# A change to a kernel

A Trainium2 kernel in raw Bass. Each change is traced through the code before it is run; then its result is given, and at the end why.

## The inputs

From the reference program:

~~~python
kernel_name = 'mk_prb_d1_jaxref_r2_1632b0'
~~~

The reference program's inputs, by name, type and shape:

~~~text
L0_attn_x: float32 [8, 1024, 512]
L0_attn_wq: float32 [512, 16, 32]
L0_attn_wk: float32 [512, 16, 32]
L0_attn_wv: float32 [512, 16, 32]
L0_attn_wo: float32 [512, 512]
L0_attn_omega: float32 [128, 32]
L0_attn_ln1_g: float32 [512]
L0_attn_ln1_b: float32 [512]
L0_attn_w1: float32 [512, 2048]
L0_attn_b1: float32 [2048]
L0_attn_w2: float32 [2048, 512]
L0_attn_b2: float32 [512]
L0_attn_ln2_g: float32 [512]
L0_attn_ln2_b: float32 [512]
L0_ffn_W_r: float32 [512, 512]
L0_ffn_W_k: float32 [512, 512]
L0_ffn_W_v: float32 [512, 512]
L0_ffn_mu_r: float32 [512]
L0_ffn_mu_k: float32 [512]
~~~

## The kernel

This version passes the check below. Parts that the changes do not touch are left out, as marked.

~~~python
import concourse.bass as bass
from concourse import mybir
from collections import namedtuple
from contextlib import ExitStack, nullcontext
FP32 = mybir.dt.float32
FP32R = mybir.dt.float32r
ALU = mybir.AluOpType
ACT = mybir.ActivationFunctionType
AX = mybir.AxisListType
P = 128
D = 512
H = 16
KD = D // H
M = 128
FF = 2048
NC = D // P
HC = P // KD
FC = FF // P
KW = KD + 2
TG = 2
GT = TG * P
W = D
KB = 1024
SBUF_START, SBUF_END = 16512, 229344
ATTEND = (("wk_hi", 8192), ("wk_lo", 8192), ("wr_hi", 8192), ("wr_lo", 8192), ("mix0_hi", 4096), ("mix0_lo", 4096),
# ... lines 26 to 33 left out
ATTEND_LATE = (("sq", 128), ("top", 128), ("below", 128), ("den", 128), ("rden", 128), ("mask", 32), ("n1_stats", 64),
               ("n1_mv", 32), ("n1_base", 32), ("n1_negmean", 32), ("n1_power", 32), ("n1_rstd", 32), ("n1_shift", 32),
               ("gain", 2048), ("offset", 2048), ("y_turned", 4096))
FFN_ALONE = (("hid0", 2048), ("hid1", 2048), ("bias2", 2048), ("gain2", 2048), ("offset2", 2048), ("bias1", 64),
             ("n2_stats", 64), ("n2_base", 32), ("n2_negmean", 32), ("n2_power", 32), ("n2_rstd", 32), ("n2_shift", 32))
FFN_LATE = (("t3_2_lo", 1024), ("t3_3_hi", 1024), ("t3_3_lo", 1024), ("t3_4_hi", 1024),
            ("t3_4_lo", 1024), ("t3_5_hi", 1024), ("t3_5_lo", 1024), ("t3_6_hi", 1024), ("t3_6_lo", 1024),
            ("t3_7_lo", 1024), ("hs", 2048))
FFN_OVER = (("wa0_hi", "wk_hi", 0), ("wa0_lo", "wk_hi", 4096), ("wb0_hi", "wk_hi", 8192), ("wb0_lo", "wk_hi", 12288),
# ... lines 43 to 58 left out
KEYS_OVER = (("wk_hi", "wk_hi", 0), ("wk_lo", "wk_lo", 0), ("wq_hi", "wr_hi", 0), ("wq_lo", "wr_lo", 0),
# ... lines 60 to 65 left out
             ("e0", "kvz_hi", 0), ("e1", "pT_late", 0), ("kv_sum0", "mix1_hi", 0), ("kv_sum1", "mix1_hi", 2048),
             ("v_sum0", "mix1_lo", 0), ("v_sum1", "mix1_lo", 2048), ("omegaT", "omegaT", 0), ("ident", "ident", 0))
SHARED = (("wk_hi", (P, NC, D), FP32R), ("wk_lo", (P, NC, D), FP32R), ("wr_hi", (P, NC, D), FP32R),
          ("wr_lo", (P, NC, D), FP32R), ("wv_hi", (P, NC, D), FP32R), ("wv_lo", (P, NC, D), FP32R),
          ("wo_hi", (P, NC, D), FP32R), ("wo_lo", (P, NC, D), FP32R), ("mix0_hi", (P, NC, GT), FP32R),
          ("mix0_lo", (P, NC, GT), FP32R), ("qT", (P, NC, GT), FP32),
          ("xTf", (P, NC, 1 + GT), FP32), ("mu", (P, 2, NC), FP32), ("diff", (P, NC, GT), FP32),
          ("mixed", (P, NC, GT), FP32), ("sq_all", (P, 32, TG, H), FP32), ("gate", (P, TG, D), FP32),
          ("xb", (P, TG, D), FP32), ("y", (P, TG, D), FP32), ("omegaT", (P, M), FP32),
          ("ident", (P, P), FP32))
KEYS_LATE = (("z_sum", 8192), ("z_all", 8192), ("kv_out", 2176), ("fold_rows", 128), ("z_turned", 2048), ("z_rows", 256), ("floor", 512), ("om4", 512),
             ("sq", 128), ("top", 128), ("below", 128), ("n0_stats", 64), ("n0_mv", 32), ("n0_base", 32),
             ("n0_negmean", 32), ("n0_power", 32), ("n0_rstd", 32), ("n0_shift", 32))
USCALE = float(KD) ** -0.25
FLOOR = 1e-6 * float(M) ** 0.5
EPS0, EPS1 = 1e-5, 1e-6
TERMS = ((0, 0), (0, 1), (1, 0))
class Scope:
    def __init__(self, nc, name, places=None, shared=()):
        self.nc, self.name, self.places, self.shared, self.sems = nc, name, places, shared, []
    def sbuf_tensor(self, name, shape, dt):
        if name in self.shared:
            return nullcontext(self.shared[name])
        if self.places is None:
            return self.nc.sbuf_tensor(self.name + name, shape, dt)
        return nullcontext(self.nc.alloc_sbuf_tensor_at(self.name + name, shape, dt, offset=self.places[name]))
    def psum_tensor(self, name, shape, dt):
        return self.nc.psum_tensor(self.name + name, shape, dt)
    def sem(self, name):
        self.sems.append(self.nc.alloc_semaphore(self.name + name))
        return self.sems[-1]
def end_of(nc, *scopes):
    nc.all_engine_barrier()
    nc.clear_and_free_semaphores([s for scope in scopes for s in scope.sems])
    nc.all_engine_barrier()
Early = namedtuple("Early", "scope q_loaded x_loaded mu_loaded carried diff_ready mix_full mix_hi mix_ready sums_stored")
Programs = namedtuple("Programs", "sync gpsimd scalar vector tensor scope")
def lay_out(at, *tensors):
    places = {}
    for name, size in tensors:
        places[name] = at
        at += size
    assert at <= SBUF_END
    return places, at
def tile_of(cols, t):
    return cols.rearrange("p (n t) -> p t n", t=TG)[:, t]
def load_turned(sp, dst, src, loaded):
    for b in range(HC):
        sp.dma_start(dst[b * KD:(b + 1) * KD, :, :].rearrange("p c (a n) -> p c a n", a=HC),
                     src.rearrange("(a i) (c b) n -> b i c a n", a=HC, b=HC)[b]).then_inc(loaded, 16)
class Bank:
    def __init__(self, mem, ctx, name):
        self.t = ctx.enter_context(mem.psum_tensor(name, [P, W], FP32))
        self.full = mem.sem(name + "_full")
        self.free = mem.sem(name + "_free")
BankAt = namedtuple("BankAt", "t")
class Pair:
    def __init__(self, mem, ctx, name, shape):
        self.hi = ctx.enter_context(mem.sbuf_tensor(name + "_hi", shape, FP32R))
        self.lo = ctx.enter_context(mem.sbuf_tensor(name + "_lo", shape, FP32R))
    def __getitem__(self, key):
        return (self.hi[key], self.lo[key])
def f32(ap):
    return ap.bitcast(FP32)
def wait(eng, sem, value):
    if isinstance(value, int) and value <= 0:
        return
    eng.wait_ge(sem, value)
def wait_alone(eng, sem, value, passed):
    wait(eng, sem, value)
    eng.sem_inc(passed, 1)
def product(pe, out, stationary, moving, start, stop):
    for n, (a, b) in enumerate(TERMS):
        last = pe.matmul(out, stationary[a], moving[b], start=start and n == 0,
                         stop=stop and n == len(TERMS) - 1)
    return last
def halves(bank):
    return bank.t[:, :].rearrange("p (a n) -> p a n", a=2)
def by_half(bank):
    return bank[:, :].rearrange("p (a n) -> p a n", a=2)
def by_head(bank):
    return bank[:, :].rearrange("p (h k) -> p h k", h=H)
def by_group(dram):
    return dram.rearrange("(g t p) d -> g p t d", t=TG, p=P)
def by_pairs(dram):
    return dram.rearrange("(g p t) d -> g p t d", t=TG, p=P)
def row_on_all(vector, n):
    return vector.rearrange("(a n) -> a n", a=1).broadcast_to([P, n])
def make_identity(pool, ident, made):
    pool.memset(ident[:, :], 0.0).then_inc(made, 1)
    pool.wait_ge(made, 1)
    pool.affine_select(out=ident[:, :], in_=ident[:, :], compare_op=ALU.not_equal, fill=1.0, base=0,
                       pattern=[[-1, P]], channel_multiplier=1).then_inc(made, 1)
def split_weights(mem, ctx, name, weights, stages, banks=(), ident=None):
    loaded = [mem.sem(f"{name}_loaded{s}") for s in range(len(stages))]
    turned_full = mem.sem(name + "_turned")
    rounded = mem.sem(name + "_rounded")
    done = mem.sem(name + "_split")
    ns = len(stages)
    steps, through, fills = [], [], 0
    for n, (_, dst, turned) in enumerate(weights):
        if turned:
            for m in range(TG):
                cols = tuple(d[:, :, m * P:(m + 1) * P] for d in dst)
                bank = banks[fills % len(banks)].t[:, :].rearrange("p (c n) -> p c n", c=NC)
                steps.append((n, bank, cols, fills, m))
                fills += 1
        else:
            steps.append((n, stages[n % ns], dst, None, None))
        through.append(len(steps))
    every = range(len(weights))
    def load(sp, part=every):
        for n in part:
            src = weights[n][0]
            if n >= ns:
                sp.wait_ge(done, through[n - ns])
            sp.dma_start(stages[n % ns], src).then_inc(loaded[n % ns], 16)
    def turn(pe, at):
        for k, (n, _, _, fill, m) in enumerate(steps):
            if k not in at:
                continue
            pe.wait_ge(loaded[n % ns], 16 * (n // ns + 1))
            if fill >= len(banks):
                pe.wait_ge(done, k - len(banks) + 1)
            for c in range(NC):
                last = pe.transpose(banks[fill % len(banks)].t[:, c * P:(c + 1) * P],
                                    stages[n % ns][:, m, c * P:(c + 1) * P], ident[:, :])
            last.then_inc(turned_full, 1)
    def hi(act, part=every, at=range(len(steps))):
        for k, (n, src, dst, fill, _) in enumerate(steps):
            if n not in part or k not in at:
                continue
            if fill is None:
                act.wait_ge(loaded[n % ns], 16 * (n // ns + 1))
            else:
                act.wait_ge(turned_full, fill + 1)
            act.activation(dst[0], src, ACT.Copy).then_inc(rounded, 1)
    def lo(dve, part=every, at=range(len(steps))):
        for k, (n, src, dst, _, _) in enumerate(steps):
            if n not in part or k not in at:
                continue
            dve.wait_ge(rounded, k + 1)
            dve.tensor_tensor(dst[1], src, f32(dst[0]), ALU.subtract).then_inc(done, 1)
    return load, turn, hi, lo, done, through
class Norm:
    def __init__(self, mem, ctx, name, eps):
        def sb(n, shape):
            return ctx.enter_context(mem.sbuf_tensor(f"{name}_{n}", shape, FP32))
# ... lines 214 to 225 left out
    def init(self, pool):
        pool.memset(self.power[:, :], -0.5).then_inc(self.root, 1)
    def reduce(self, dve, g, tiles):
        c, n = self.chain, 6
        for t in range(TG):
            dve.bn_stats(self.stats[:, t, :], tiles[t]).then_inc(c, 1)
        for t in range(TG):
            wait_alone(dve, c, g * n + 1 + t, self.passed)
            dve.bn_aggr(self.mv[:, t, :], self.stats[:, t, :]).then_inc(c, 1)
        dve.wait_ge(c, g * n + 4)
        dve.tensor_scalar(self.base[:, :], self.mv[:, :, 1], self.eps, None, ALU.add).then_inc(c, 1)
        dve.tensor_scalar(self.negmean[:, :], self.mv[:, :, 0], -1.0, None, ALU.mult).then_inc(c, 1)
    def invert(self, pool, g):
        pool.wait_ge(self.chain, g * 6 + 6)
        pool.wait_ge(self.root, g + 1)
        pool.tensor_tensor(self.rstd[:, :], self.base[:, :], self.power[:, :], ALU.pow).then_inc(self.root, 1)
        pool.wait_ge(self.root, g + 2)
        pool.tensor_tensor(self.shift[:, :], self.negmean[:, :], self.rstd[:, :], ALU.mult).then_inc(self.ready, 1)
PE_KEYS_END = (("keys", "k", 0, -1), ("keys", "k", 1, -1), ("keys", "kv", 0, -3), ("keys", "proj", 0, -2),
               ("keys", "q", 0, -1), ("keys", "q", 1, -1), ("keys", "proj", 1, -2), ("keys", "fold", 0, -3),
               ("keys", "v", 0, -1), ("keys", "v", 1, -1), ("next", "turn", 0, 0), ("keys", "kv", 0, -2),
               ("keys", "proj", 0, -1), ("next", "turn", 1, 0), ("next", "turn", 2, 0), ("next", "turn", 3, 0),
               ("next", "turn", 4, 0), ("next", "turn", 5, 0), ("keys", "fold", 0, -2), ("keys", "proj", 1, -1),
               ("next", "turn", 6, 0), ("next", "turn", 7, 0), ("next", "turn", 8, 0), ("next", "turn", 9, 0),
               ("next", "turn", 10, 0), ("next", "turn", 11, 0), ("keys", "kv", 0, -1), ("keys", "fold", 0, -1))
DVE_KEYS_END = (("keys", "v_sum", 1, -2), ("keys", "sq_q", 0, -2), ("keys", "sq_q", 1, -2), ("keys", "turn_k", 0, -1),
                ("keys", "turn_k", 1, -1), ("keys", "kv", 0, -3), ("keys", "top", 0, -2), ("keys", "sq", 0, -1),
                ("keys", "z", 0, -3), ("keys", "turn_q", 0, -1), ("keys", "top", 1, -2), ("keys", "sq", 1, -1),
                ("keys", "turn_q", 1, -1), ("keys", "sq_q", 0, -1), ("keys", "sq_q", 1, -1), ("next", "first", 0, 0),
                ("keys", "kv", 0, -2), ("keys", "top", 0, -1), ("next", "lo", 0, 0), ("next", "lo", 1, 0),
                ("next", "lo", 2, 0), ("keys", "z", 0, -2), ("next", "mixed", 0, 0), ("keys", "top", 1, -1),
                ("keys", "v_sum", 0, -1), ("keys", "v_sum", 1, -1), ("next", "lo", 3, 0), ("next", "lo", 4, 0),
                ("next", "lo", 5, 0), ("next", "lo", 6, 0), ("next", "lo", 7, 0), ("next", "lo", 8, 0),
                ("next", "lo", 9, 0), ("next", "lo", 10, 0), ("next", "lo", 11, 0), ("keys", "kv", 0, -1),
                ("keys", "z", 0, -1), ("next", "lo", 12, 0), ("next", "lo", 13, 0))
ACT_KEYS_END = (("keys", "k", 0, -1), ("keys", "k", 1, -1), ("keys", "exp", 0, -2), ("keys", "exp", 1, -2),
                ("keys", "exp", 2, -2), ("keys", "exp", 3, -2), ("keys", "q", 0, -1), ("keys", "q", 1, -1),
                ("keys", "exp", 4, -2), ("keys", "exp", 5, -2), ("keys", "exp", 6, -2), ("keys", "exp", 7, -2),
                ("keys", "fold", 0, -3), ("keys", "v_out", 0, -1), ("keys", "v_out", 1, -1), ("next", "hi", 0, 0),
                ("next", "hi", 1, 0), ("next", "hi", 2, 0), ("keys", "exp", 0, -1), ("keys", "exp", 1, -1),
                ("keys", "exp", 2, -1), ("keys", "exp", 3, -1), ("next", "hi", 3, 0), ("next", "hi", 4, 0),
                ("next", "hi", 5, 0), ("keys", "fold", 0, -2), ("next", "mix", 0, 0), ("keys", "exp", 4, -1),
                ("keys", "exp", 5, -1), ("keys", "exp", 6, -1), ("keys", "exp", 7, -1), ("next", "hi", 6, 0),
                ("next", "hi", 7, 0), ("next", "hi", 8, 0), ("next", "hi", 9, 0), ("next", "hi", 10, 0),
                ("next", "hi", 11, 0), ("next", "hi", 12, 0), ("keys", "fold", 0, -1), ("next", "hi", 13, 0))
POOL_KEYS_END = (("keys", "z", 0, -2), ("keys", "z", 1, -2), ("keys", "z", 2, -2), ("keys", "z", 3, -2),
                 ("keys", "z", 4, -2), ("keys", "z", 5, -2), ("keys", "z", 6, -2), ("keys", "z", 7, -2),
                 ("next", "diff", 0, 0), ("keys", "z", 0, -1), ("keys", "z", 1, -1), ("keys", "z", 2, -1),
                 ("keys", "z", 3, -1), ("next", "mix", 0, 0), ("keys", "z", 4, -1), ("keys", "z", 5, -1),
                 ("keys", "z", 6, -1), ("keys", "z", 7, -1))
SP_KEYS_END = (("next", "w", 0, 0), ("next", "w", 1, 0), ("next", "w", 2, 0), ("keys", "u", 0, -2),
               ("keys", "kt_out", 0, -1), ("keys", "kt_in", 0, -1), ("keys", "sums", 0, -3), ("keys", "u", 0, -1),
               ("next", "x", 0, 0), ("next", "mu", 0, 0), ("next", "w", 3, 0), ("next", "w", 4, 0),
               ("keys", "sums", 0, -2), ("next", "w", 5, 0), ("next", "w", 6, 0), ("next", "q", 0, 0),
               ("next", "w", 7, 0), ("keys", "sums", 0, -1))
def keys_pass(nc, places, shared, early, wo, w_r, w_k, w_v, mu_r, mu_k, x, wq, wk, wv, omega, xn_d, xT_d, xt_d, kt_d, u_d, kv_d, n_batches, groups_per_batch):
    G = n_batches * groups_per_batch
    GB = groups_per_batch
    x_g, xn_g = by_pairs(x), by_pairs(xn_d)
    mem = Scope(nc, "keys_", places, {name: shared[name] for name in ("omegaT", "ident", "sq_all")})
    ctx = ExitStack()
    with ctx:
        def sb(name, shape, dt=FP32):
            return ctx.enter_context(mem.sbuf_tensor(name, shape, dt))
        def sem(name):
            return mem.sem(name)
        w = {n: Pair(mem, ctx, "w" + n, [P, NC, D]) for n in "qkv"}
        omT = sb("omegaT", [P, M])
        ident = sb("ident", [P, P])
        om4 = sb("om4", [P, HC * KD])
        xin = sb("xin", [P, TG, D])
        xn = sb("xn", [P, TG, D])
        xT = [Pair(mem, ctx, f"xT{n}", [P, NC, GT]) for n in range(2)]
        xT_whole = [sb(f"xT_whole{n}", [P, NC, GT]) for n in range(2)]
        xn_turned = sb("xn_turned", [P, H, KD, TG])
        uk_turned = sb("uk_turned", [P, H, KD, TG])
# ... lines 302 to 322 left out
        norm = Norm(mem, ctx, "n0", EPS0)
        w_next = {n: (shared[f"w{n}_hi"], shared[f"w{n}_lo"]) for n in ("k", "r", "v", "o")}
        qT_next, mix_next = shared["qT"], (shared["mix0_hi"], shared["mix0_lo"])
        xT_next, mu_next = shared["xTf"], shared["mu"]
        diff_next, mixed_next = shared["diff"], shared["mixed"]
        ring = [ctx.enter_context(mem.psum_tensor(f"ring{n}", [P, W], FP32)) for n in range(3)]
        sums = ctx.enter_context(mem.psum_tensor("sums", [P, W], FP32))
# ... lines 330 to 335 left out
        x_loaded, xn_ready, xn_stored = sem("x_loaded"), sem("xn_ready"), sem("xn_stored")
        first_turned, x_split = sem("first_turned"), sem("x_split")
        x_turned, xt_stored, xt_loaded = sem("x_turned"), sem("xt_stored"), [sem(f"xt_loaded{n}") for n in range(2)]
        k_turned, kt_stored, k_loaded = sem("k_turned"), sem("kt_stored"), [sem(f"k_loaded{n}") for n in range(2)]
# ... lines 340 to 345 left out
        xT_hi, u_turned, u_stored, q_sq_ready = sem("xT_hi"), sem("u_turned"), sem("u_stored"), sem("q_sq_ready")
        xT_stored = sem("xT_stored")
        sq_ready = [sem(f"sq_ready{t}") for t in range(TG)]
        top_ready, below_ready = sem("top_ready"), sem("below_ready")
        e_ready = [sem(f"e_ready{t}") for t in range(TG)]
        z_added = [sem(f"z_added{t}") for t in range(TG)]
        z_moved, z_reduced = sem("z_moved"), sem("z_reduced")
        sums_stored = early.sums_stored
        flat = [e[t][:, :, :].rearrange("p c (a n) -> p (c a) n", a=1) for t in range(TG)]
        stages = [flat[n // 2][:, n % 2 * TG:n % 2 * TG + TG, :] for n in range(2 * TG)]
        stages += [pk_in for pk_in in (z_sum[:, 0:TG, :], z_sum[:, TG:NC, :])]
        halves_of = []
        for n, src in (("k", wk), ("q", wq), ("v", wv)):
            view = src.rearrange("(c p) h k -> p c (h k)", p=P)
            for c in range(0, NC, TG):
                halves_of.append((view[:, c:c + TG, :], w[n][:, c:c + TG, :], False))
        load_w, _, hi_w, lo_w, w_split, _ = split_weights(mem, ctx, "w1", halves_of, stages)
        n_w = len(halves_of)
        next_stages = [shared[name] for name in ("gate", "xb", "y")]
        next_banks = [BankAt(bank) for bank in ring]
        next_halves = []
        for n, src in (("k", w_k), ("r", w_r), ("v", w_v), ("o", wo)):
            view = src.rearrange("(c p) n -> p c n", p=P)
            for c in range(0, NC, TG):
                if n == "o":
                    next_halves.append((view[:, c:c + TG, :], [d[:, c:c + TG, :] for d in w_next[n]], False))
                else:
                    next_halves.append((view[:, c:c + TG, :], [d[:, :, c * P:(c + TG) * P] for d in w_next[n]], True))
        load_next, turn_next, hi_next, lo_next, next_split, next_through = split_weights(
            mem, ctx, "w2", next_halves, [stage[:, :, :] for stage in next_stages], next_banks, ident)
        def matrix(n):
            return range(n * n_w // 3, (n + 1) * n_w // 3)
        def pieces(g):
            return range(NC) if g == G - 1 else range((g + 1) % GB, (g + 1) % GB + 1) if g >= GB - 1 else ()
        def pieces_before(g):
            return max(0, g - GB + 1)
        def fold_bank(g, c):
            return feat[c].t if g == G - 1 else sums
        def first_bank(n):
            return (sums, ring[2])[n]
        def rows(j):
            return slice(j * KD, (j + 1) * KD)
        PE_BODY = [("k", 0, 1), ("k", 1, 1), ("kv", 0, -1), ("proj", 0, 0), ("q", 0, 1), ("q", 1, 1), ("v", 0, 1),
                   ("proj", 1, 0), ("fold", 0, -1), ("v", 1, 1)]
        DVE_BODY = [("v_sum", 1, 0), ("sq_q", 0, 0), ("sq_q", 1, 0), ("turn_k", 0, 1), ("turn_k", 1, 1),
                    ("kv", 0, -1), ("top", 0, 0), ("sq", 0, 1), ("stats", 0, 3), ("z", 0, -1), ("split", 0, 2), ("split", 1, 2),
                    ("top", 1, 0), ("sq", 1, 1), ("v_sum", 0, 1), ("turn_q", 0, 1), ("turn_q", 1, 1), ("turn_x", 0, 3)]
        ACT_BODY = [("k", 0, 1), ("k", 1, 1), ("exp", 0, 0), ("exp", 1, 0), ("exp", 2, 0), ("exp", 3, 0),
                    ("split", 0, 2), ("split", 1, 2), ("q", 0, 1), ("q", 1, 1), ("norm", 0, 3), ("v_out", 0, 1),
                    ("fold", 0, -1), ("exp", 4, 0), ("exp", 5, 0), ("exp", 6, 0), ("exp", 7, 0), ("v_out", 1, 1)]
        POOL_BODY = [("z", 0, 0), ("z", 1, 0), ("stats", 0, 3), ("z", 2, 0), ("z", 3, 0), ("z", 4, 0), ("z", 5, 0),
                     ("z", 6, 0), ("z", 7, 0)]
        SP_BODY = [("u", 0, 0), ("xt_in", 0, 2), ("kt_out", 0, 1), ("kt_in", 0, 1), ("whole", 0, 2), ("sums", 0, -1),
                   ("x", 0, 4), ("xn", 0, 3), ("xt_out", 0, 3)]
        HEAD = [("x", 0, 0), ("stats", 0, 0), ("weights", 0, 0), ("norm", 0, 0), ("first", 0, 0), ("first", 1, 0),
                ("x", 0, 1), ("xn", 0, 0), ("turn_x", 0, 0), ("xt_out", 0, 0), ("xt_in", 0, 0), ("stats", 0, 1),
                ("weights", 1, 0), ("k", 0, 0), ("norm", 0, 1), ("xn", 0, 1), ("x", 0, 2), ("turn_x", 0, 1),
                ("weights", 2, 0), ("k", 1, 0), ("turn_k", 0, 0), ("sq", 0, 0), ("turn_k", 1, 0), ("sq", 1, 0),
                ("xt_out", 0, 1), ("xt_in", 0, 1), ("whole", 0, 0), ("kt_out", 0, 0), ("kt_in", 0, 0), ("whole", 0, 1),
                ("q", 0, 0), ("stats", 0, 2), ("q", 1, 0), ("split", 0, 1), ("split", 1, 1), ("norm", 0, 2), ("x", 0, 3),
                ("xn", 0, 2), ("v", 0, 0), ("v_out", 0, 0), ("v_sum", 0, 0), ("turn_q", 0, 0), ("turn_q", 1, 0),
                ("turn_x", 0, 2), ("xt_out", 0, 2), ("v", 1, 0), ("v_out", 1, 0)]
        def run(eng, do, order, head=HEAD):
            def body(g, b, i):
                for job, n, lead in order:
                    if isinstance(g, int) and not 0 <= g + lead < G:
                        continue
                    own_b, own_i = (i + lead) // GB, (i + lead) % GB
                    if job == "fold" and not pieces(g + lead) or job == "sums" and NC - 1 not in pieces(g + lead):
                        continue
                    do(job, n, g + lead, b + own_b if own_b else b, own_i)
# ... lines 417 to 420 left out
        def last_groups(do, do_next, order):
            for where, job, n, g in order:
                if where == "next":
                    do_next(job, n)
                elif job == "fold" and not pieces(G + g) or job == "sums" and NC - 1 not in pieces(G + g):
                    continue
                else:
                    do(job, n, G + g, (G + g) // GB, (G + g) % GB)
        block = ctx.enter_context(nc.Block())
        @block.sync
        def _(sp):
            for j in range(HC):
                sp.dma_start(om4[:, j * KD:(j + 1) * KD], omega).then_inc(omega_loaded, 16)
            def do(job, n, g, b, i):
# ... lines 435 to 445 left out
                if job == "xt_in":
                    sp.wait_ge(xt_stored, 16 * g + 16)
                    wait(sp, x_split, 2 * (g - 1))
                    if g > 1:
                        wait_alone(sp, xT_stored, 16 * (g - 1), sp_passed)
                    load_turned(sp, xT_whole[g % 2], xt_d[g], xt_loaded[g % 2])
                if job == "whole":
                    wait_alone(sp, xt_loaded[g % 2], 64 * (g // 2 + 1), sp_passed)
                    sp.dma_start(xT_d[g], xT_whole[g % 2][:, :, :]).then_inc(xT_stored, 16)
                if job == "kt_out":
                    wait_alone(sp, k_turned, TG * g + TG, sp_passed)
                    sp.dma_start(kt_d[g], uk_turned[:, :, :, :].rearrange("p b j t -> p b (j t)")).then_inc(kt_stored, 16)
                if job == "kt_in":
                    wait_alone(sp, kt_stored, 16 * g + 16, sp_passed)
                    for j in range(HC):
                        wait(sp, feat[j].full, TG * (g - 1))
                    load_turned(sp, kT[g % 2], kt_d[g], k_loaded[g % 2])
                if job == "u":
                    wait_alone(sp, u_turned, TG * g + TG, sp_passed)
                    sp.dma_start(u_d[g], uq_turned[:, :, :, :].rearrange("p b j t -> p b (j t)")).then_inc(u_stored, 16)
                if job == "sums":
                    b = (g + 1) // GB - 1
                    wait_alone(sp, fold_out, NC * b + NC, sp_passed)
                    sp.dma_start(kv_d[b], kv_out[:, :, :].rearrange("p h k -> p (h k)")).then_inc(sums_stored, 16)
            def do_next(job, n):
                if job == "mu":
                    for m, src in enumerate((mu_k, mu_r)):
                        with nc.allow_non_contiguous_dma(reason="one vector of the model width"):
                            sp.dma_start(mu_next[:, m, :], src.rearrange("(c p) -> p c", p=P)).then_inc(early.mu_loaded, 16)
                if job == "w":
                    if n == 0:
                        sp.wait_ge(xn_ready, TG * G)
                    if n == 1:
                        sp.wait_ge(x_turned, TG * G)
                        sp.wait_ge(xn_stored, 16 * G)
                    load_next(sp, (n,))
                if job == "x":
                    sp.wait_ge(early.carried, 1)
                    sp.dma_start(xT_next[:, :, 1:1 + GT], xT_d[0]).then_inc(early.x_loaded, 16)
                if job == "q":
                    for j in range(HC):
                        sp.wait_ge(feat[j].full, TG * G)
                    sp.wait_ge(u_stored, 16)
                    load_turned(sp, qT_next, u_d[0], early.q_loaded)
            run(sp, do, SP_BODY)
            last_groups(do, do_next, SP_KEYS_END)
            sp.wait_ge(xn_stored, 16 * G)
            sp.wait_ge(xt_stored, 16 * G)
            sp.wait_ge(kt_stored, 16 * G)
            sp.wait_ge(xT_stored, 16 * G)
            sp.wait_ge(u_stored, 16 * G)
        @block.gpsimd
        def _(pool):
            make_identity(pool, ident, ident_made)
            norm.init(pool)
            pool.memset(kv_out[:, :, :], 0.0).then_inc(fold_made, 1)
            pool.wait_ge(ident_made, 2)
            pool.tensor_tensor(fold_rows[:, :], ident[:, 0:KD], ident[:, KD:2 * KD], ALU.add).then_inc(fold_made, 1)
            for j in range(2, HC):
                pool.wait_ge(fold_made, j)
                pool.tensor_tensor(fold_rows[:, :], fold_rows[:, :], ident[:, j * KD:(j + 1) * KD], ALU.add)\
                    .then_inc(fold_made, 1)
            pool.memset(floor[:, :], FLOOR).then_inc(fold_made, 1)
# ... lines 509 to 525 left out
            def do_next(job, n):
                if job == "diff":
                    pool.wait_ge(early.carried, 1)
                    pool.wait_ge(early.x_loaded, 16)
                    pool.wait_ge(u_turned, TG * G)
                    pool.tensor_tensor(diff_next[:, :, :], xT_next[:, :, 1:1 + GT], xT_next[:, :, 0:GT], ALU.subtract)\
                        .then_inc(early.diff_ready, 1)
                if job == "mix":
                    pool.wait_ge(early.mix_hi, 1)
                    pool.tensor_tensor(mix_next[1][:, :, :], mixed_next[:, :, :], f32(mix_next[0][:, :, :]), ALU.subtract)\
                        .then_inc(early.mix_ready, 1)
# ... lines 537 to 539 left out
        def _(act):
            act.wait_ge(omega_turned, 1)
            act.activation(omT[:, :], sums[:, 0:M], ACT.Copy).then_inc(omega_ready, 1)
            def do(job, n, g, b, i):
                if job == "weights":
# ... lines 545 to 557 left out
                if job == "split":
                    act.wait_ge(xt_loaded[g % 2], 64 * (g // 2 + 1))
                    for t in range(TG):
                        wait(act, v_full[t], g - 1)
                    act.activation(xT[g % 2].hi[:, 2 * n:2 * n + 2, :], xT_whole[g % 2][:, 2 * n:2 * n + 2, :], ACT.Copy)\
                        .then_inc(xT_hi, 1)
                if job == "q":
# ... lines 565 to 604 left out
            def do_next(job, n):
                if job == "hi":
                    for t in range(TG):
                        act.wait_ge((k_full, q_full, v_full, v_full)[n // 4][t], G)
                    hi_next(act, at=(n,))
                if job == "mix":
                    act.wait_ge(early.mix_full, 1)
                    act.activation(mix_next[0][:, :, :], mixed_next[:, :, :], ACT.Copy).then_inc(early.mix_hi, 1)
# ... lines 613 to 615 left out
        def _(dve):
            def do(job, n, g, b, i):
# ... lines 618 to 623 left out
                if job == "first":
                    dve.wait_ge(xT_hi, n + 1)
                    dve.tensor_tensor(xT[0].lo[:, 2 * n:2 * n + 2, :], by_half(first_bank(n)),
                                      f32(xT[0].hi[:, 2 * n:2 * n + 2, :]), ALU.subtract).then_inc(x_split, 1)
                if job == "split":
                    dve.wait_ge(xT_hi, 2 * g + n + 1)
                    dve.tensor_tensor(xT[g % 2].lo[:, 2 * n:2 * n + 2, :], xT_whole[g % 2][:, 2 * n:2 * n + 2, :],
                                      f32(xT[g % 2].hi[:, 2 * n:2 * n + 2, :]), ALU.subtract).then_inc(x_split, 1)
                if job == "turn_x":
                    wait(dve, xt_stored, 16 * g)
# ... lines 634 to 685 left out
                if job == "kv":
# ... lines 687 to 691 left out
                    if i == 0:
                        dve.tensor_copy(total, sums[:, :]).then_inc(kv_added, 1)
                    else:
                        dve.tensor_tensor(total, sums[:, :], total, ALU.add).then_inc(kv_added, 1)
            def do_next(job, n):
                if job == "first":
# ... lines 698 to 714 left out
        def _(pe):
            pe.wait_ge(omega_loaded, 16 * HC)
            pe.wait_ge(ident_made, 2)
            pe.transpose(sums[:, 0:P], om4[:, :], ident[:, :]).then_inc(omega_turned, 1)
            pe.wait_ge(omega_ready, 1)
            def do(job, n, g, b, i):
# ... lines 721 to 727 left out
                if job in ("q", "k", "v"):
                    if g == 0:
                        pe.wait_ge(w_split, ("kqv".index(job) + 1) * (n_w // 3))
                    pe.wait_ge(x_split, 2 * g + 2)
                    if job == "k":
                        bank, full = k_bank[n], k_full[n]
# ... lines 734 to 759 left out
                if job == "kv":
                    wait(pe, kv_added, g)
                    wait(pe, fold_out, pieces_before(g))
                    if g == 0:
                        pe.wait_ge(x_split, 2)
                    for t in range(TG):
                        pe.wait_ge(v_free[t], g + 1)
# ... lines 767 to 802 left out
            def do_next(job, n):
                if job == "turn":
                    if n < len(ring):
                        pe.wait_ge((q_free[1], v_free[0], v_free[1])[n], G)
                    turn_next(pe, (n,))
# ... lines 808 to 813 left out
def attend_pass(nc, places, shared, early, ln1_g, ln1_b, w2, xn_d, xT_d, u_d, kv_d, y_d, yT_d, r_d,
                den_d, rden_d, part_d, n_batches, groups_per_batch):
    G = n_batches * groups_per_batch
    GB = groups_per_batch
    S = GB * GT
    xn_g, y_g, r_g = by_pairs(xn_d), by_pairs(y_d), by_group(r_d)
    mem = Scope(nc, "attend_", places, shared)
    ctx = ExitStack()
    with ctx:
        def sb(name, shape, dt=FP32):
            return ctx.enter_context(mem.sbuf_tensor(name, shape, dt))
        def sem(name):
            return mem.sem(name)
        w = {n: Pair(mem, ctx, "w" + n, [P, NC, D]) for n in ("k", "r", "v", "o")}
        omT = sb("omegaT", [P, M])
        ident = sb("ident", [P, P])
# ... lines 830 to 832 left out
        mu = sb("mu", [P, 2, NC])
        sq_all = sb("sq_all", [P, 32, TG, H])
        xb = sb("xb", [P, TG, D])
# ... lines 836 to 844 left out
        gate = sb("gate", [P, TG, D])
# ... lines 846 to 861 left out
        turn = ctx.enter_context(mem.psum_tensor("turn", [P, W], FP32))
# ... lines 863 to 890 left out
        PE_BODY = [("num", 0, -1), ("num", 1, -1), ("num", 2, -1), ("num", 3, -1), ("max", 0, 0), ("k", 0, 0),
                   ("max", 1, 0), ("k", 1, 0), ("r", 0, 0), ("below", 0, 0), ("feat", 0, 0), ("r", 1, 0), ("out", 0, 0),
                   ("feat", 1, 0), ("out", 1, 0), ("wo", 0, -1), ("wo", 1, -1)]
        DVE_BODY = [("top", 0, 0), ("top", 1, 0), ("recip", 0, -1), ("below", 0, 0), ("mix", 0, 1), ("exp", 0, 0),
                    ("o", 0, -1), ("out", 0, 0), ("turn_y", 0, -2), ("hi", 1, 0), ("out", 1, 0), ("mix", 1, 1), ("wo", 0, -1),
                    ("wo", 1, -1), ("stats", 0, -1), ("part_lo", 0, 0)]
        ACT_BODY = [("num", 0, -1), ("num", 1, -1), ("num", 2, -1), ("num", 3, -1), ("norm", 0, -2), ("k", 0, 0),
                    ("k", 1, 0), ("below", 0, 0), ("kv", 0, 0), ("r", 0, 0), ("exp", 0, 0), ("mix", 0, 1), ("r", 1, 0),
                    ("oT", 0, -1), ("exp", 1, 0), ("mix", 1, 1), ("part_hi", 0, 0)]
        POOL_BODY = [("diff", 0, 1), ("k", 0, 0), ("k", 1, 0), ("norm", 0, -2), ("mix", 0, 1), ("oT", 0, -1),
                     ("stats", 0, -1), ("mix", 1, 1),
                   ("part_sums", 0, 0)]
        SP_BODY = [("load_x", 0, 1), ("q", 0, 1), ("den_store", 0, -1), ("den_load", 0, -1), ("rden_store", 0, -1),
# ... lines 904 to 906 left out
        HEAD = [("mix", 1)]
        OF_BATCH = {"kv": 0, "part_load": 0, "part_sums": 0, "part_hi": 1, "part_lo": 2, "part_store": 3}
        def run(eng, do, order):
            def body(g, b, i):
                for job, n, lead in order:
                    if isinstance(g, int) and not 0 <= g + lead < G:
                        continue
                    if job in OF_BATCH and i != OF_BATCH[job]:
                        continue
                    do(job, n, g + lead, b, (i + lead) % GB)
            for job, n in HEAD:
                do(job, n, 0, 0, 0)
            for g in range(G - 1):
                body(g, g // GB, g % GB)
        def load_kv(sp, b):
            sp.wait_ge(early.sums_stored, 16 * b + 16)
            sp.dma_start(kv_in[:, :, :, :].rearrange("p c j k -> p (c j k)"), kv_d[b]).then_inc(kv_loaded, 16)
        def sync(sp):
# ... lines 925 to 928 left out
            def do(job, n, g, b, i):
# ... lines 930 to 940 left out
                if job == "part_load":
                    wait_alone(sp, part_ready, 2 * b, sp_passed)
                    sp.dma_start(part[:, :, :].rearrange("p (a d) k -> p a (d k)", a=2),
                                 w2.rearrange("(n a p) k -> n p a k", a=2, p=P)[b]).then_inc(part_loaded, 16)
                if job == "part_store":
                    wait_alone(sp, part_ready, 2 * b + 2, sp_passed)
# ... lines 947 to 967 left out
                if job == "xb":
                    wait(sp, wo_free[0], g)
                    if not (isinstance(g, int) and g == 0):
                        wait_alone(sp, wo_free[1], g, sp_passed)
                    sp.dma_start(xb[:, :, :], xn_g[g]).then_inc(xb_loaded, 16)
                if job == "store_r":
                    for t in range(TG):
                        sp.wait_ge(out_free[t], g + 1)
                    sp.dma_start(r_g[g], gate[:, :, :]).then_inc(r_stored, 16)
                if job == "store_y":
                    sp.wait_ge(offsets, TG * g + TG)
# ... lines 979 to 1029 left out
        def scalar(act):
            def exps(cc, j, g):
                act.wait_ge(feat[j].full, 4 * g + 3 + cc)
                act.activation(feat[j].t[:, :], feat[j].t[:, :], ACT.Exp).then_inc(e_ready[j], 1)
            def do(job, n, g, b, i):
# ... lines 1035 to 1057 left out
                if job == "r":
                    act.wait_ge(r_full[n], g + 1)
                    wait(act, r_stored, 16 * g)
                    act.activation(gate[:, n, :], gated[n].t[:, :], ACT.Tanh, scale=0.5).then_inc(r_free[n], 1)
                if job == "k":
                    act.wait_ge(k_full[n], g + 1)
# ... lines 1064 to 1168 left out
            def rows(j):
                return slice(j * KD, (j + 1) * KD)
# ... lines 1171 to 1256 left out
def feed_forward_pass(nc, places, left, ident, x, w1, b1, w2, b2, ln2_g, ln2_b, y_d, yT_d, r_d, part_d, out, n_groups):
    G = n_groups
    x_g, y_g, r_g, out_g = by_group(x), by_group(y_d), by_group(r_d), by_group(out)
    NH = FC // 2
    HB = 4
    NQ = 3
    Q = D // 2
    mem = Scope(nc, "ffn_", places)
    ctx = ExitStack()
    with ctx:
        def sb(name, shape, dt=FP32):
            return ctx.enter_context(mem.sbuf_tensor(name, shape, dt))
        def sem(name):
            return mem.sem(name)
# ... lines 1271 to 1291 left out
        sums = [result[0].t, hidden[2].t, hidden[3].t, result[1].t]
# ... lines 1293 to 1310 left out
        for n in range(NH):
            cols = slice(n * 2 * P, (n + 1) * 2 * P)
            pieces.append((a_view[:, :, cols], wa[n][:, :, :], NC))
            pieces.append((b_view[:, 2 * n:2 * n + 2, :], wb[n][:, :, :], 2))
        def stage(k):
            return stages[k % len(stages)].rearrange("p (c n) -> p c n", c=pieces[k][2])
        loaded = [sem(f"w3_loaded{n}") for n in range(len(stages))]
        rounded, w_split = sem("w3_rounded"), sem("w3_split")
        ns = len(stages)
        PE_BODY = [("w1", 1, 0), ("w1", 2, 0), ("w2", 0, 0), ("w1", 3, 0), ("w2", 1, 0), ("w1", 4, 0), ("w2", 2, 0),
                   ("w1", 5, 0), ("w2", 3, 0), ("w1", 6, 0), ("w2", 4, 0), ("w1", 7, 0), ("w2", 5, 0),
                   ("w2", 6, 0), ("w1", 0, 1), ("w2", 7, 0)]
        ACT_BODY = [("w1", 1, 0), ("hs", 1, 0), ("w1", 2, 0), ("end", 0, -1), ("hs", 2, 0), ("w1", 3, 0), ("hs", 3, 0),
                    ("w1", 4, 0), ("hs", 4, 0), ("w1", 5, 0), ("hs", 5, 0), ("w1", 6, 0), ("hs", 6, 0), ("turn", 0, 1),
                    ("w1", 7, 0), ("hs", 7, 0), ("w1", 0, 1), ("hs", 0, 1)]
        DVE_BODY = [("w1", 1, 0), ("hs", 1, 0), ("stats", 0, -1), ("w1", 2, 0), ("hs", 2, 0), ("w1", 3, 0), ("hs", 3, 0),
# ... lines 1327 to 1329 left out
        POOL_BODY = [("end", 0, 0)]
        SP_BODY = [("t", 2, 0), ("t", 3, 0), ("t", 4, 0), ("end", 0, -1), ("base", 0, 0), ("t", 5, 0), ("t", 6, 0),
                   ("t", 7, 0), ("y", 0, 1), ("t", 0, 1), ("t", 1, 1)]
        def run(eng, do, order, head=()):
            for job, n, g in head:
                do(job, n, g)
            for g in range(1, G):
                for job, n, lead in order:
                    if g + lead < G:
                        do(job, n, g + lead)
        def step(g, n):
            return NH * (g - 1) + n
        def bank_use(g, n):
            return n // HB if g == 0 else NH // HB + NH // 2 * (g - 1) + n // 2
        def room(n):
            return ((left.k_full, G), (left.r_full, G), (left.r_full, G), (left.out_full, G), (left.num_full, NC * G),
                    (left.num_full, NC * G), (left.wo_full, G), (left.wo_full, G))[n]
        def sync(sp):
            def do(job, n, g):
# ... lines 1349 to 1359 left out
                if job == "weights":
# ... lines 1361 to 1365 left out
                    for k in (2 * n, 2 * n + 1):
                        wait(sp, w_split, k - ns + 1)
                        sp.dma_start(stage(k), pieces[k][0]).then_inc(loaded[k % ns], 16)
                    if n == 0:
                        for dst, src in ((bias2[:, :], row_on_all(b2, D)), (gain[:, :], row_on_all(ln2_g, D)),
# ... lines 1371 to 1409 left out
            def rest():
                run(sp, do, SP_BODY)
                do("end", 0, G - 1)
# ... lines 1413 to 1435 left out
            def rest():
                run(pool, do, POOL_BODY)
            return do, rest
        def scalar(act):
            def do(job, n, g):
                if job == "weights":
# ... lines 1442 to 1444 left out
                    for k in (2 * n, 2 * n + 1):
                        act.wait_ge(loaded[k % ns], 16 * (k // ns + 1))
                        act.activation(pieces[k][1][0], stage(k), ACT.Copy).then_inc(rounded, 1)
                if job == "turn":
                    if g == 0:
# ... lines 1450 to 1510 left out
            def rest():
                run(act, do, ACT_BODY, (("w1", 0, 1), ("hs", 0, 1)))
                do("end", 0, G - 1)
# ... lines 1514 to 1612 left out
            def rest():
                run(dve, do, DVE_BODY, (("w1", 0, 1), ("hs", 0, 1)))
                do("stats", 0, G - 1)
# ... lines 1616 to 1671 left out
            def rest():
                run(pe, do, PE_BODY, (("w1", 0, 1),))
            return do, rest
        return Programs(sync, gpsimd, scalar, vector, tensor, mem), y_loaded, stored
PE_CROSSING = (("attend", "num", 0, -2), ("attend", "num", 1, -2), ("attend", "num", 2, -2), ("attend", "num", 3, -2),
# ... lines 1677 to 1686 left out
DVE_CROSSING = (("attend", "top", 0, -1), ("attend", "top", 1, -1), ("attend", "recip", 0, -2),
# ... lines 1688 to 1696 left out
ACT_CROSSING = (("attend", "num", 0, -2), ("attend", "num", 1, -2), ("attend", "num", 2, -2), ("attend", "num", 3, -2),
# ... lines 1698 to 1706 left out
POOL_CROSSING = (("attend", "norm", 0, -3), ("attend", "k", 0, -1), ("attend", "k", 1, -1), ("attend", "oT", 0, -2),
                 ("attend", "stats", 0, -2), ("attend", "norm", 0, -2), ("attend", "oT", 0, -1),
                 ("ffn", "base", 0, 0), ("attend", "stats", 0, -1), ("attend", "norm", 0, -1), ("ffn", "end", 0, 0))
SP_CROSSING = (("attend", "part_store", 0, -1), ("attend", "den_store", 0, -2), ("attend", "xb", 0, -2), ("attend", "den_load", 0, -2),
# ... lines 1711 to 1720 left out
def performer_and_gated_block(nc, x, wq, wk, wv, wo, omega, ln1_g, ln1_b, w1, b1, w2, b2, ln2_g, ln2_b,
                              w_r, w_k, w_v, mu_r, mu_k, out):
    B, S, _ = x.shape
# ... lines 1724 to 1727 left out
    xn_d = nc.dram_tensor("xn_d", rows, FP32, kind="Internal").ap()
    xT_d = nc.dram_tensor("xT_d", [n_groups, P, NC, GT], FP32, kind="Internal").ap()
    xt_d = nc.dram_tensor("xt_d", [n_groups, P, H, KD * TG], FP32, kind="Internal").ap()
    kt_d = nc.dram_tensor("kt_d", [n_groups, P, H, KD * TG], FP32, kind="Internal").ap()
    u_d = nc.dram_tensor("u_d", [n_groups, P, H, KD * TG], FP32, kind="Internal").ap()
    y_d = nc.dram_tensor("y_d", rows, FP32, kind="Internal").ap()
    yT_d = nc.dram_tensor("yT_d", [n_groups, P, H, KD * TG], FP32, kind="Internal").ap()
    r_d = nc.dram_tensor("r_d", rows, FP32, kind="Internal").ap()
    kv_d = nc.dram_tensor("kv_d", [B, P, H * KW], FP32, kind="Internal").ap()
# ... lines 1737 to 1746 left out
    shared = {name: nc.alloc_sbuf_tensor_at("shared_" + name, list(shape), dt, offset=places[name])
              for name, shape, dt in SHARED}
    keys_pass(nc, keys_places, shared, early, wo, w_r, w_k, w_v, mu_r, mu_k, x_rows, wq, wk, wv, omega, xn_d, xT_d, xt_d, kt_d, u_d,
              kv_d, B, S // GT)
    den_d = nc.dram_tensor("den_d", [n_groups, HC, NC, GT], FP32, kind="Internal").ap()
    rden_d = nc.dram_tensor("rden_d", [n_groups, HC, NC, GT], FP32, kind="Internal").ap()
    part_d = nc.dram_tensor("part_d", [FC // 2, P, 4, 2, D // 2], FP32, kind="Internal").ap()
    attend, left, ident = attend_pass(nc, places, shared, early, ln1_g, ln1_b, w2, xn_d, xT_d, u_d, kv_d, y_d, yT_d, r_d, den_d,
                                      rden_d, part_d, B, S // GT)
# ... lines 1756 to 1759 left out
    def crossing(eng, attend_do, ffn_do, order):
        for where, job, n, g in order:
            if where == "attend":
                attend_do(job, n, n_groups + g, B - 1, S // GT + g)
            else:
                ffn_do(job, n, g)
    with nc.Block() as block:
        @block.sync
        def _(sp):
            attend_do, (ffn_do, ffn_rest) = attend.sync(sp), ffn.sync(sp)
            crossing(sp, attend_do, ffn_do, SP_CROSSING)
            ffn_rest()
            sp.wait_ge(y_loaded, 16 * n_groups)
            sp.wait_ge(stored, 16 * n_groups + 16)
        @block.gpsimd
        def _(pool):
            attend_do, (ffn_do, ffn_rest) = attend.gpsimd(pool), ffn.gpsimd(pool)
            crossing(pool, attend_do, ffn_do, POOL_CROSSING)
            ffn_rest()
        @block.scalar
        def _(act):
            attend_do, (ffn_do, ffn_rest) = attend.scalar(act), ffn.scalar(act)
            crossing(act, attend_do, ffn_do, ACT_CROSSING)
            ffn_rest()
        @block.vector
        def _(dve):
            attend_do, (ffn_do, ffn_rest) = attend.vector(dve), ffn.vector(dve)
            crossing(dve, attend_do, ffn_do, DVE_CROSSING)
            ffn_rest()
        @block.tensor
        def _(pe):
            attend_do, (ffn_do, ffn_rest) = attend.tensor(pe), ffn.tensor(pe)
            crossing(pe, attend_do, ffn_do, PE_CROSSING)
            ffn_rest()
    end_of(nc, attend.scope, ffn.scope, early.scope)
_INS = ['L0_attn_x', 'L0_attn_wq', 'L0_attn_wk', 'L0_attn_wv', 'L0_attn_wo', 'L0_attn_omega', 'L0_attn_ln1_g',
        'L0_attn_ln1_b', 'L0_attn_w1', 'L0_attn_b1', 'L0_attn_w2', 'L0_attn_b2', 'L0_attn_ln2_g', 'L0_attn_ln2_b',
        'L0_ffn_W_r', 'L0_ffn_W_k', 'L0_ffn_W_v', 'L0_ffn_mu_r', 'L0_ffn_mu_k']
_OUTS = [((8, 1024, 512), 'float32')]
def kernel(**inputs):
# ... lines 1800 to 1805 left out
    for name in _INS:
        a = _np.ascontiguousarray(inputs[name])
        arrays[f"in_{name}_dram"] = a
        args.append(nc.dram_tensor(f"in_{name}_dram", a.shape, _mybir.dt.from_np(a.dtype), kind="ExternalInput").ap())
    for i, (shape, dtype) in enumerate(_OUTS):
        dt = _mybir.dt.from_np(_np.dtype(dtype))
        args.append(nc.dram_tensor(f"out_{i}_dram", shape, dt, kind="ExternalOutput").ap())
# ... lines 1813 to 1817 left out
~~~

## The check

Each version is built for the chip and then run in the instruction-level simulator with its race detector on. The run must end, and the outputs must be finite and agree with the reference within bounds. A version can fail by a data race, a semaphore race, a deadlock, NaN or inf, wrong values, a read of memory that it has not written, or a refusal by the build. The simulator fills memory that was never written with NaN and refuses most reads of bytes that still belong to an earlier tile. The race detector takes semaphore waits and drains, with what follows from them, as order. Queue order serves between TensorE's matmuls and transposes, except in the row-tile case below; on another engine it does not order a compute instruction's write after an earlier compute instruction's read, whatever the distance. It also counts as data races, when nothing orders them, two engines on one PSUM bank and 32-partition quadrant, reads included; two matmuls from different row tiles of one tiling mode into one bank and quadrant; and two Pool instructions in which different Q7 cores both read or both write the same 16 partitions, the cores being counted from each operand's start partition. A wait on an engine's compute instruction covers its earlier compute instructions. Most reads of SBUF or PSUM bytes last written under another tensor's name are refused, padding included.

## Change 1, to the kernel above

~~~diff
--- before.py
+++ after.py
@@ -274,10 +274,9 @@
                  ("keys", "z", 3, -1), ("next", "mix", 0, 0), ("keys", "z", 4, -1), ("keys", "z", 5, -1),
                  ("keys", "z", 6, -1), ("keys", "z", 7, -1))
 SP_KEYS_END = (("next", "w", 0, 0), ("next", "w", 1, 0), ("next", "w", 2, 0), ("keys", "u", 0, -2),
-               ("keys", "kt_out", 0, -1), ("keys", "kt_in", 0, -1), ("keys", "sums", 0, -3), ("keys", "u", 0, -1),
-               ("next", "x", 0, 0), ("next", "mu", 0, 0), ("next", "w", 3, 0), ("next", "w", 4, 0),
-               ("keys", "sums", 0, -2), ("next", "w", 5, 0), ("next", "w", 6, 0), ("next", "q", 0, 0),
-               ("next", "w", 7, 0), ("keys", "sums", 0, -1))
+               ("keys", "kt_out", 0, -1), ("keys", "kt_in", 0, -1), ("next", "w", 3, 0), ("next", "w", 4, 0),
+               ("keys", "u", 0, -1), ("next", "x", 0, 0), ("next", "mu", 0, 0), ("next", "w", 5, 0),
+               ("next", "w", 6, 0), ("next", "q", 0, 0), ("next", "w", 7, 0), ("keys", "sums", 0, -1))
 def keys_pass(nc, places, shared, early, wo, w_r, w_k, w_v, mu_r, mu_k, x, wq, wk, wv, omega, xn_d, xT_d, xt_d, kt_d, u_d, kv_d, n_batches, groups_per_batch):
     G = n_batches * groups_per_batch
     GB = groups_per_batch
@@ -361,7 +360,8 @@
                 halves_of.append((view[:, c:c + TG, :], w[n][:, c:c + TG, :], False))
         load_w, _, hi_w, lo_w, w_split, _ = split_weights(mem, ctx, "w1", halves_of, stages)
         n_w = len(halves_of)
-        next_stages = [shared[name] for name in ("gate", "xb", "y")]
+        next_stages = [shared[name][:, :, :] for name in ("gate", "xb", "y")]
+        next_stages += [whole[:, :, :].rearrange("p (a c) n -> p a (c n)", a=TG) for whole in xT_whole]
         next_banks = [BankAt(bank) for bank in ring]
         next_halves = []
         for n, src in (("k", w_k), ("r", w_r), ("v", w_v), ("o", wo)):
@@ -372,7 +372,7 @@
                 else:
                     next_halves.append((view[:, c:c + TG, :], [d[:, :, c * P:(c + TG) * P] for d in w_next[n]], True))
         load_next, turn_next, hi_next, lo_next, next_split, next_through = split_weights(
-            mem, ctx, "w2", next_halves, [stage[:, :, :] for stage in next_stages], next_banks, ident)
+            mem, ctx, "w2", next_halves, next_stages, next_banks, ident)
         def matrix(n):
             return range(n * n_w // 3, (n + 1) * n_w // 3)
         def pieces(g):
@@ -478,6 +478,9 @@
                     if n == 1:
                         sp.wait_ge(x_turned, TG * G)
                         sp.wait_ge(xn_stored, 16 * G)
+                    if n == 3:
+                        sp.wait_ge(xT_stored, 16 * G)
+                        sp.wait_ge(x_split, 2 * G)
                     load_next(sp, (n,))
                 if job == "x":
                     sp.wait_ge(early.carried, 1)
~~~

### Trace

**Step 1. The hunks.**
- Hunk 1, `SP_KEYS_END`: drops `("keys","sums",0,-3)` and `("keys","sums",0,-2)`; moves `w3`, `w4` up to just after `kt_in(-1)`, ahead of `u(-1)`, `x`, `mu`. Touches `sums_stored`, `fold_out`, `kv_d`, SP order.
- Hunk 2: `next_stages` grows from 3 to 5 with views of `xT_whole[0]`, `xT_whole[1]`; `ns` becomes 5, giving five `w2_loaded` semaphores and new indices `n % ns`, `n // ns`, `through[n - ns]`.
- Hunk 3: passes `next_stages` as they are; the slicing moved into hunk 2.
- Hunk 4: before load 3, SP waits `xT_stored >= 16*G` and `x_split >= 2*G`.

**Step 2. Constants.** The output is (8, 1024, 512), so B = 8, GT = 256, GB = 4, G = 32. NC = 4, TG = 2.

**Step 3. Do the dropped `sums` jobs lose a store?** `last_groups` skips the job when `NC - 1 not in pieces(G + g)`. For g = 29, `(29+1) % 4 = 2`, pieces = {2}: skipped. For g = 30, `31 % 4 = 3`, pieces = {3}: the job ran. It set `b = 31 // 4 - 1 = 6`, waited `fold_out >= 28` and stored `kv_d[6]`. For g = 31, pieces = {0..3}, b = 7, wait `fold_out >= 32`, store `kv_d[7]`. In the body, `sums` (lead -1) runs for groups 6, 10, 14, 18, 22, 26 (b = 0..5), then 30.

Does the body loop reach group 30, that is trip g = 31? The loop lines of `run` (417 to 420) are left out. The printed orders bound it: `SP_KEYS_END` holds `u(-2)` = group 30 (lead 0), `kt_out(-1)` = group 31 (lead 1) and `sums(-3)` = group 29 (lead -1), all belonging to trip 30. If `run` also ran trip 30, `u(30)` would be issued twice. So the body ends at trip 29, whose `sums` is group 28. The store of `kv_d[6]` existed only in the removed entry. After the change `sums_stored` receives six body stores plus b = 7: 7 × 16 = 112, against 128 before.

**Step 4. Who waits on `sums_stored`?** `load_kv`: `sp.wait_ge(early.sums_stored, 16 * b + 16)` then a DMA from `kv_d[b]`.
- b = 0..5 need 16..96: met.
- b = 6 needs 112: met by the store of b = 7, which writes `kv_d[7]`. The load then reads `kv_d[6]`, an internal DRAM row that no printed line writes any more. The simulator gives NaN there or refuses the read.
- b = 7 needs 128: never reached, so SP stops in the attend pass.

Is there an earlier waiter? `kv_out` is reused by each batch, so its writer must follow the previous batch's store. That writer is not printed (ACT 565 to 604, DVE 634 to 685); `sums_stored = early.sums_stored` is bound in `keys_pass` and shared by the engine programs. Two cases follow from the counts. With a guard of `16*b` before batch 7's pieces, the need is 112 while only 96 stand. The store that would give 112 waits `fold_out >= 32`, which includes batch 7's own pieces: a cycle inside the keys pass. Without such a guard the keys pass ends and the first fault is the read of `kv_d[6]`, followed by the stop at 128.

**Step 5. Shapes and legality of the new stages.** `xT_whole` is [128, 4, 256] fp32; `"p (a c) n -> p a (c n)"` with a = 2 gives [128, 2, 512], contiguous, 4096 bytes a partition, the shape of `gate`. The source `view[:, c:c+2, :]` is [128, 2, 512] fp32, so the SP DMA has no cast. PE transposes `stage[:, m, c*P:(c+1)*P]`, a [128, 128] fp32 SBUF operand. No SBUF is added; two more semaphores are allocated, and the total cannot be formed from the printed lines.

**Step 6. Stage indices.** Eight halves: n = 0..5 turned (steps 2n, 2n+1), n = 6, 7 plain (steps 12, 13); `through = [2,4,6,8,10,12,13,14]`.
- n = 0,1,2 go to gate, xb, y; n = 3,4 to `xT_whole[0]`, `[1]`; readers wait `loaded[n] >= 16`.
- n = 5,6,7 go to stages 0,1,2 after `done >= through[0..2]` = 2, 4, 6; readers wait 32.

`done >= 2` means `lo` steps 0 and 1 finished, which follow `hi`, which follow `turned_full`, so the transposes reading gate are complete before load 5 overwrites it. Each `loaded` semaphore has one DMA in flight. Reads of `xT_whole` come after the DMA written under that same name.

**Step 7. Are the last readers of `xT_whole` done before loads 3 and 4?** Readers: the `whole` DMA (`then_inc(xT_stored, 16)`), ACT `split`, DVE `split`. `xT_stored >= 512` covers all 32 stores. `x_split` counts 2 from `first` plus 2 × 31 = 64 = `2*G`; DVE's split waits `xT_hi >= 2*g+n+1`, so ACT's reads are covered. The `xt_in` writes precede `whole` through `xt_loaded`. Load 4 is issued after SP passed these waits. `whole(31)` and `split(31)` have lead 2, trip 29, so both counts are reachable. This closes on the two added lines.

**Step 8. Does the new SP order make a cycle?** `w3`, `w4` no longer wait on `done`, so standing early blocks nothing. `w5` waits `done >= 2` after `x` and `mu`; DVE's `lo 0`, `lo 1` come after `first`, `kv(-2)`, `top(0,-1)`, and need PE turns 0, 1 of load 0. Formerly `w3` waited the same value at a later place than `mu`, and `w5` now stands there. `w6` needs `lo 3`, which follows DVE `mixed`, fed by `x` and `mu`, both already issued. `q` waits `feat[j].full >= 64`, from PE `proj(1,-1)`, after turns 0..5 (loads 0..2); satisfied without later SP jobs. `w7` needs `lo 5`. No cycle from the reordering.

**Step 9. Later users of those bytes.** `xT_whole`'s place comes from `KEYS_OVER` lines that are left out, so whether `qT`, `xTf`, `diff` or `mixed` overlay it is not decidable here. The last reads are PE turns 6..9; SP's `q` load is ordered only after `proj(1,-1)`, before those turns. An overlay would give a race or a refused read; no printed line shows one.

**Step 10. Weighing.** The staging change closes in steps 5 to 8. The loss of `("keys","sums",0,-2)` is certain on every schedule: `sums_stored` ends at 112 at best, `kv_d[6]` is never stored, and the printed wait for 128 cannot be met. The order of faults: a stop in the keys pass at batch 7's fold if the reuse of `kv_out` is guarded by that count; otherwise the unwritten read of `kv_d[6]`, then the stop in `load_kv` for b = 7. The overlay of step 9 is only possible. The version is expected to fail, most likely by deadlock on `sums_stored`, with the unwritten read as second candidate.

Verdict before the run: it deadlocks (chance of passing: 3 in 100).

### Result

The version deadlocked.

~~~text
DeadlockException: Deadlock detected!
simulate(): machine quiescent with 11 timeline(s) still parked — deadlock:
  Core 0: ACT waits for SP, SP waits for ACT.
  Core 0: ACT is stuck at I-5282 (Activation, kernel.py:605): early_sums_stored (Sem108) is 96 and must be >= 112. SP I-1256 (DMACopy, kernel.py:469) would add 16, but comes 1 instruction after I-1255, where SP is stuck.
  Core 0: SP is stuck at I-1255 (EventSemaphore, just before kernel.py:469): keys_fold_out (Sem157) is 28 and must be >= 32. ACT I-5282 (Activation, kernel.py:605) would add 1, but ACT is stuck at it; 3 more instructions would add to it.
  Core 0: PL is stuck at I-13293 (EventSemaphore, just after kernel.py:527): barrier_Pool_Activation_PE_DVE_SP_gather (Sem96) is 1 and must be >= 4. ACT I-13284 (Drain, just after kernel.py:202) would add 1, but comes 8 instructions after I-5282, where ACT is stuck; 22 more instructions would add to it.
  Core 0
~~~

## Why change 1 failed

Another version passed the same check. Against the failing version:

~~~diff
--- before.py
+++ after.py
@@ -276,7 +276,8 @@
 SP_KEYS_END = (("next", "w", 0, 0), ("next", "w", 1, 0), ("next", "w", 2, 0), ("keys", "u", 0, -2),
                ("keys", "kt_out", 0, -1), ("keys", "kt_in", 0, -1), ("next", "w", 3, 0), ("next", "w", 4, 0),
                ("keys", "u", 0, -1), ("next", "x", 0, 0), ("next", "mu", 0, 0), ("next", "w", 5, 0),
-               ("next", "w", 6, 0), ("next", "q", 0, 0), ("next", "w", 7, 0), ("keys", "sums", 0, -1))
+               ("keys", "sums", 0, -2), ("next", "w", 6, 0), ("next", "q", 0, 0), ("next", "w", 7, 0),
+               ("keys", "sums", 0, -1))
 def keys_pass(nc, places, shared, early, wo, w_r, w_k, w_v, mu_r, mu_k, x, wq, wk, wv, omega, xn_d, xT_d, xt_d, kt_d, u_d, kv_d, n_batches, groups_per_batch):
     G = n_batches * groups_per_batch
     GB = groups_per_batch
~~~

The change removed `("keys", "sums", 0, -2)` from `SP_KEYS_END`. With G = 32 and GB = 4, that entry is group 30, where `pieces(30)` = {3} holds `NC - 1`, so it ran, with b = 31 // 4 − 1 = 6. It was the only store of `kv_d[6]`, and its DMA took `sums_stored` from 96 to 112. Dropping `("keys", "sums", 0, -3)` was harmless: `pieces(29)` = {2}, skipped.

After the change six stores (b = 0..5) leave 96. The message shows ACT at I-5282 needing 112; that line is not printed and likely guards the reuse of `kv_out` by batch 7's fold. SP's only remaining `sums` job, b = 7, first waits `fold_out >= NC * b + NC` = 32, and the count is 7 × 4 = 28. The missing four begin with I-5282. Each engine waits for the other.

The deciding rule comes from the code's counts, confirmed by the message. The repair restores the entry between `w5` and `w6`: it waits for 28, stores `kv_d[6]` and gives 112. This is a cure, since the missing data is written again. The arithmetic holds on any schedule, so a chip would hang too; the Trainium skill, Debugging Trainium Hangs, lists unsatisfiable semaphore waits as a cause of hangs.

The trace in hindsight. Steps 3 and 4 decided it: the lost store of b = 6, then 96 against 112 and `fold_out` short of 32. The guard rested on left-out ACT lines and was given as one of two cases; the message settles it. The loop bound in step 3 was inferred around left-out lines; the value 96 agrees.

Step 8 holds: the former `w3` and the new `w5` both stand directly after `mu` and wait `done >= 2`.

The unwritten `kv_d[6]` read and the stop at 128 share the cause and are absent from the passing version. The overlay doubted in step 9 raised nothing there either.

To carry over. When entries are removed from a hand-written tail order such as `SP_KEYS_END`, evaluate the skip condition for each removed group to see which ones ran, then recount the semaphore they increment against every wait on it.
